# A change to a kernel

A Trainium2 kernel in raw Bass. Each change is traced through the code before it is run; then its result is given, and at the end why.

## The inputs

From the reference program:

~~~python
kernel_name = 'mk_hybrid_d1_jaxref_r8_f18a81'
~~~

The reference program's inputs, by name, type and shape:

~~~text
L0_attn_a_hidden_states: float32 [1, 2048, 256]
L0_attn_a_Wq_idx: float32 [256, 256]
L0_attn_a_bq_idx: float32 [256]
L0_attn_a_Wk_idx: float32 [256, 256]
L0_attn_a_bk_idx: float32 [256]
L0_attn_a_idx_w: float32 [4]
L0_attn_a_w_ctrl: float32 [256]
L0_attn_a_b_ctrl: float32 []
L0_attn_a_Wq: float32 [256, 3072]
L0_attn_a_W_dkv: float32 [256, 128]
L0_attn_a_kv_norm_w: float32 [64]
L0_attn_a_W_ukv: float32 [64, 4096]
L0_attn_a_Wo: float32 [2048, 256]
L0_attn_b_w_dkv: float32 [128, 256]
L0_attn_b_w_q: float32 [256, 256]
L0_attn_b_w_uk: float32 [256, 128]
L0_attn_b_w_uv: float32 [256, 128]
L0_attn_b_w_o: float32 [256, 256]
L0_ffn_gate_w: float32 [256, 8]
L0_ffn_w1: float32 [8, 256, 224]
L0_ffn_w2: float32 [8, 224, 256]
L0_ffn_w3: float32 [8, 256, 224]
L0_ffn_sw1: float32 [256, 224]
L0_ffn_sw2: float32 [224, 256]
L0_ffn_sw3: float32 [256, 224]
L0_ffn_expert_bias: float32 [8]
~~~

## The kernel

This version passes the check below. Parts that the changes do not touch are left out, as marked.

~~~python
from contextlib import ExitStack
import concourse.bass as bass
from concourse import mybir
F32 = mybir.dt.float32
F32R = mybir.dt.float32r
BF16 = mybir.dt.bfloat16
U32 = mybir.dt.uint32
I32 = mybir.dt.int32
ALU = mybir.AluOpType
ACT = mybir.ActivationFunctionType
AX = mybir.AxisListType
P = 128
S = 2048
D = 256
NT = S // P
KC = D // P
CH = 512
NCH = S // CH
LN_EPS = 1e-5
NEG = -1.0e9
HA, DN, DR, DV, RANK = 16, 128, 64, 128, 64
# ... lines 22 to 24 left out
GH = 4
LAG, FLIP_AT, SCORES_BY, Y_AT, PROJECT_AT = 3, 0.4, 0.75, (0.1, 0.3), 1 + 3e-6
SCALE_A = 1.0 / float(DN + DR) ** 0.5
HB = 16
DHB = D // HB
SLOPE = 0.0625
KVB = 128
SCALE_B = float(DHB) ** -0.5
R_LO, R_HI2, R_ALIBI, R_MAX = 16, 32, 48, 49
HIDE = -1.0e30
E, HID, TOPK = 8, 224, 2
EE = E + 1
HH = HID // 2
SLOTS = TOPK * S // P + E
# ... lines 39 to 50 left out
        self.eng, self.sem, self.n = eng, sem, 0
# ... lines 52 to 60 left out
    def sb(self, name, shape, dt=F32):
        return self.enter_context(self.nc.sbuf_tensor(f"{self.tag}_{name}", shape, dt))
    def sem(self, name):
        self.used.append(self.enter_context(self.nc.semaphore(f"{self.tag}_{name}")))
        return self.used[-1]
# ... lines 66 to 73 left out
def layernorm(nc, tag, x, xT, bank, ident, mean, rstd):
    DEEP = 4
    with Phase(nc, tag) as phase:
        sb, sem = phase.sb, phase.sem
# ... lines 78 to 81 left out
        xn = [sb(f"xn{p}", [P, D]) for p in range(DEEP)]
# ... lines 83 to 89 left out
        with nc.Block() as block:
            @block.vector
            def _(dve):
                with dve.Fori(0, NT // DEEP) as i:
                    for p in range(DEEP):
                        at = bass.ds(i * DEEP + p, 1)
# ... lines 96 to 112 left out
                with dve.Fori(0, NT // DEEP) as i:
                    for p in range(DEEP):
                        t = i * DEEP + p
# ... lines 116 to 119 left out
            def _(act):
                act.wait_ge(var_ready, 1)
                nc.scalar.activation(std[:], var[:], ACT.Sqrt).then_inc(std_ready, 1)
                act.sem_inc(stored, DEEP)
                with act.Fori(0, NT // DEEP) as i:
                    for p in range(DEEP):
                        t = i * DEEP + p
                        act.wait_ge(turned, t + 1 + DEEP)
                        nc.scalar.activation(xT[:, :, bass.ds(t * P, P)],
# ... lines 129 to 131 left out
            def _(pe):
                pe.sem_inc(turned, DEEP)
                with pe.Fori(0, NT // DEEP) as i:
                    for p in range(DEEP):
                        t = i * DEEP + p
                        pe.wait_ge(xn_ready, t + 1)
                        pe.wait_ge(stored, t + 1)
                        for c in range(KC):
                            last = nc.tensor.transpose(bank[p][:, c * P:(c + 1) * P], xn[p][:, c * P:(c + 1) * P],
                                                       ident[:])
                        last.then_inc(turned, 1)
def index_mask(nc, arg, x, xT, bank, const, bias, empty, filled, sent):
    with Phase(nc, "ix") as phase:
        sb, sem = phase.sb, phase.sem
# ... lines 146 to 156 left out
        with Phase(nc, "ixp") as inner:
# ... lines 158 to 163 left out
            zeros = sbi("zeros", [P, SLOTS // 4, D])
# ... lines 165 to 179 left out
            with nc.Block() as block:
                @block.sync
                def _(sp):
# ... lines 183 to 195 left out
                    for n in range(4):
                        sp.dma_start(sent[n * SLOTS // 4 * P:(n + 1) * SLOTS // 4 * P, :].rearrange("(n p) d -> p n d", p=P),
# ... lines 198 to 204 left out
                def _(pe):
                    pe.wait_ge(loaded, LOADS * 16)
                    for n in range(HI * NCH):
# ... lines 208 to 210 left out
                        for k in range(KC):
                            last = nc.tensor.matmul(bank[n % 4][:], w_k[:, k, h, :, :].rearrange("p a d -> p (a d)"),
                                                    xT[:, k, c * CH:(c + 1) * CH], start=k == 0, stop=k == KC - 1)
# ... lines 214 to 230 left out
                def _(dve):
# ... lines 232 to 236 left out
                    nc.vector.tensor_reduce(pooled[:], xT[:], AX.X, ALU.add).then_inc(pooled_ready, 1)
# ... lines 238 to 278 left out
        for g in range(NT // GT):
            index_scores(nc, f"ixs{g}", g, xT, bank, w_q, b_q, q_stack, k_stack, k_lo, qs, relu, weight, scores, high, low)
            index_threshold(nc, f"ixt{g}", g, bank, const, scores, kth, masked, junk_act, row, flag, aim, shift,
                            places, best, pick, bad_row, unsolved, top, bias, empty, filled)
def index_scores(nc, tag, g, xT, bank, w_q, b_q, q_stack, k_stack, k_lo, qs, relu, weight, scores, high, low):
    with Phase(nc, tag) as phase:
        sem = phase.sem
# ... lines 286 to 297 left out
        with nc.Block() as block:
            @block.gpsimd
            def _(pool):
                pool.wait_ge(low_done, HI * QC)
                def stage(t, p):
                    pool.wait_ge(dotted, (t + 1) * NCH * HI)
                    nc.gpsimd.tensor_copy(qs[p][:], q_stack[:, :, slice(t * P, t * P + P) if isinstance(t, int) else
                                                            bass.ds(t * P, P)].bitcast(F32)).then_inc(staged, 1)
# ... lines 306 to 314 left out
                for t in range(2):
                    stage(t, t)
                with pool.Fori(0, GT // 2 - 1) as i:
                    for p in range(2):
                        join(i * 2 + p)
                        stage(i * 2 + p + 2, p)
# ... lines 321 to 323 left out
            def _(pe):
                pe.sem_inc(dotted, NCH * HI * 2)
                for n in range(HI * QC):
                    h, c = divmod(n, QC)
                    for k in range(KC):
                        last = nc.tensor.matmul(bank[n][:], w_q[:, k, h, :, :].rearrange("p a d -> p (a d)"),
                                                xT[:, k, g * GT * P + c * CH:g * GT * P + (c + 1) * CH],
# ... lines 331 to 391 left out
def index_threshold(nc, tag, g, bank, const, scores, kth, masked, junk_act, row, flag, aim, shift, places, best, pick,
# ... lines 393 to 395 left out
    with Phase(nc, tag) as phase:
        sem = phase.sem
# ... lines 398 to 405 left out
        with nc.Block() as block:
# ... lines 407 to 425 left out
            def _(pe):
                pe.wait_ge(bad_ready, 1)
                nc.tensor.matmul(bank[7][:, 0:1], const["mean"][:], bad_row[:], start=True, stop=True).then_inc(summed, 1)
            @block.vector
            def _(dve):
# ... lines 431 to 582 left out
                for j in range(GT):
                    t = g * GT + j
                    diag = bias[:, TRI[t + 1] - P:TRI[t + 1]]
                    step(tensor(diag, diag, const["causal"][:], ALU.min))
# ... lines 587 to 594 left out
def prepare_a(nc, arg, x, xT, bank, const, k_hi, k_lo, c_stack, w_all, w_out, nowhere, rope, xT_rows):
    with Phase(nc, "pa") as phase:
        sb, sem = phase.sb, phase.sem
# ... lines 598 to 631 left out
        with nc.Block() as block:
            @block.sync
            def _(sp):
# ... lines 635 to 649 left out
                sp.dma_start(xT_rows, xT[:]).then_inc(x_in, 16)
# ... lines 651 to 653 left out
            def _(pe):
                pe.wait_ge(dkv_in, 16)
                for t in range(NT):
                    for k in range(KC):
                        last = nc.tensor.matmul(bank[t // 4][:, t % 4 * P:(t % 4 + 1) * P], xT[:, k, t * P:(t + 1) * P],
# ... lines 659 to 676 left out
                for t in range(NT):
                    last = nc.tensor.transpose(bank[t // 4][:, t % 4 * P:(t % 4 + 1) * P], keys[:, t, :], const["ident"][:])
# ... lines 679 to 681 left out
                for t in range(NT):
                    last = nc.tensor.matmul(bank[4][0:RANK, 0:P], keys[:, t, 0:RANK], const["mean"][:],
# ... lines 684 to 686 left out
                for h in range(HA):
                    last = nc.tensor.matmul(bank[5][:, 0:D], mean_c[:], w_out[0:RANK, h, :], start=h == 0, stop=h == HA - 1)
                last.then_inc(mean_done, 1)
            @block.scalar
            def _(act):
# ... lines 692 to 704 left out
                for n in range(HA // 2):
                    act.wait_ge(absorbed, 4 + n + 1)
                    nc.scalar.activation(w_out[:, 2 * n:2 * n + 2, :], bank[4 + n % 4].rearrange("p (a n) -> p a n", a=2),
# ... lines 708 to 751 left out
def attention_a(nc, arg, x, xT, bank, const, k_hi, k_lo, c_stack, bias, empty, filled, w_all, w_out, nowhere, rope, xT_rows):
# ... lines 753 to 757 left out
    RING = 4
    with Phase(nc, "aa") as phase:
        sb, sem = phase.sb, phase.sem
# ... lines 761 to 765 left out
        prob = [[sb(f"prob0{h}", [P, S - P])[:] for h in range(GH)],
                [xT[:, h, :] for h in range(KC)] + [sb(f"prob1{h}", [P, S])[:] for h in range(KC, GH)]]
# ... lines 768 to 773 left out
        inv = [sb(f"inv{p}", [P, GH]) for p in range(2)]
# ... lines 775 to 796 left out
        score_bank, turn_bank, out_bank = bank[0:2], bank[2:2 + RING], bank[6]
        y_bank = q_bank = bank[7]
        def plan(t, left, scored, flipped, queried):
            todo = []
            for j in range(t + 1):
                todo.append((j / (t + 1), ("turn", j)))
                todo.append(((j + LAG) / (t + 1) + 2e-6, ("weigh", j)))
            if left:
                todo += [(Y_AT[pair], ("y", pair)) for pair in range(GH // 2)]
            if scored:
                n = GH * chunks[(t + 1) % NT]
                for k in range(n):
                    todo.append(((k + 0.5) / n * SCORES_BY, ("score", *divmod(k, chunks[(t + 1) % NT]))))
            if flipped:
                todo.append((FLIP_AT, ("flip",)))
            if queried:
                todo.append((PROJECT_AT, ("project",)))
            return [what for _, what in sorted(todo, key=lambda one: one[0])]
# ... lines 815 to 828 left out
        with nc.Block() as block:
# ... lines 830 to 857 left out
            def _(pe):
# ... lines 859 to 869 left out
                def flip(i, t):
# ... lines 871 to 873 left out
                    for h in range(GH):
                        last = nc.tensor.transpose(q_bank[:, h * P:(h + 1) * P], q_nat[:, h, :], const["ident"][:])
# ... lines 876 to 888 left out
                def turn(i, t, j):
# ... lines 890 to 893 left out
                    for h in range(GH):
                        last = nc.tensor.transpose(turn_bank[(TB[t] + j) % RING][:, h * P:(h + 1) * P],
                                                   prob[t % 2][h][:, j * P:(j + 1) * P], const["ident"][:])
                    last.then_inc(turned, 1)
                def weigh(i, t, j):
                    g, n = i * NT + t, i * TN + TB[t] + j
                    out, ring = out_bank, (TB[t] + j) % RING
# ... lines 901 to 907 left out
                def leave(i, t, pair):
# ... lines 909 to 913 left out
                    for h in range(2 * pair, 2 * pair + 2):
                        head = i * GH + h
                        last = nc.tensor.matmul(y_bank[:, h % 2 * D:(h % 2 + 1) * D], out_t[:, h * P:(h + 1) * P],
                                                w_out[:, head if isinstance(head, int) else bass.ds(head, 1), :],
# ... lines 918 to 950 left out
            def _(act):
# ... lines 952 to 970 left out
                def split_turned(i, t, j):
# ... lines 972 to 974 left out
                    nc.scalar.activation(pt_hi[(TB[t] + j) % RING][:], turn_bank[(TB[t] + j) % RING], ACT.Copy).then_inc(pt_hi_done, 1)
                def keep(i, t):
# ... lines 977 to 979 left out
                    nc.scalar.activation(out_t[:], out_bank, ACT.Copy).then_inc(kept, 1)
# ... lines 981 to 1002 left out
            def _(dve):
# ... lines 1004 to 1022 left out
                def split_turned(i, t, j):
# ... lines 1024 to 1026 left out
                    nc.vector.tensor_tensor(pt_lo[ring][:], turn_bank[(TB[t] + j) % RING], pt_hi[ring][:].bitcast(F32),
                                            ALU.subtract).then_inc(pt_lo_done, 1)
                def invert(i, t):
# ... lines 1030 to 1032 left out
                    nc.vector.reciprocal(inv[t % 2][:], total[t % 2][:]).then_inc(total_turned, 1)
                    dve.wait_ge(total_turned, g + 1)
                    nc.vector.tensor_scalar(inv[t % 2][:], inv[t % 2][:], filled[:, t:t + 1], None,
                                            ALU.mult).then_inc(inv_done, 1)
                def add(i, t, pair):
# ... lines 1038 to 1040 left out
                    for h in range(2 * pair, 2 * pair + 2):
                        dve.wait_ge(x_added, g * GH + h + 4 * GH)
                        nc.vector.scalar_tensor_tensor(out=x[:, t, :], in0=y_bank[:, h % 2 * D:(h % 2 + 1) * D],
                                                       scalar=inv[t % 2][:, h:h + 1], in1=x[:, t, :],
# ... lines 1045 to 1074 left out
def prepare_b(nc, arg, xT, bank, stash, values):
    with Phase(nc, "pb") as phase:
        sb, sem = phase.sb, phase.sem
# ... lines 1078 to 1089 left out
        RING = 4
        FIRST_Q, FIRST_K, FIRST_V, ALL = NCH, NCH + KC * NCH, NCH + 2 * KC * NCH, NCH + 2 * KC * NCH + NT // 2
        with nc.Block() as block:
# ... lines 1093 to 1098 left out
                for n in range(2 * KC):
                    name, m = "qk"[n // KC], n % KC
                    sp.wait_ge(lo_done, NCH * (n + 1))
                    for which in ("_hi", "_lo"):
                        sp.dma_start(stash[name + which][m * P:(m + 1) * P, :], part[name + which][:, m, :].bitcast(F32)).then_inc(stashed, 16)
                sp.wait_ge(stashed, 2 * 2 * KC * 16)
            @block.gpsimd
            def _(pool):
                nc.gpsimd.memset(values[:, :, :, DHB:], 1.0).then_inc(ones_done, 1)
            @block.tensor
            def _(pe):
                pe.wait_ge(loaded, 4 * 16)
                for n in range(ALL):
                    if n >= RING:
                        pe.wait_ge(stored, n - RING + 1)
                    if FIRST_Q <= n - RING < FIRST_V:
                        pe.wait_ge(lo_done, n - RING - FIRST_Q + 1)
                    out = bank[n % RING]
                    if n < FIRST_Q:
                        for k in range(KC):
                            last = nc.tensor.matmul(out[:], w_dkv[:, k, :], xT[:, k, n * CH:(n + 1) * CH],
                                                    start=k == 0, stop=k == KC - 1)
                    elif n < FIRST_K:
                        m, c = divmod(n - FIRST_Q, NCH)
                        for k in range(KC):
                            last = nc.tensor.matmul(out[:], w_q[:, k, m * P:(m + 1) * P], xT[:, k, c * CH:(c + 1) * CH],
                                                    start=k == 0, stop=k == KC - 1)
                    elif n < FIRST_V:
                        m, c = divmod(n - FIRST_K, NCH)
                        pe.wait_ge(stored, NCH)
                        last = nc.tensor.matmul(out[:], w_uk[:, m * P:(m + 1) * P], c_kv[:, c * CH:(c + 1) * CH],
                                                start=True, stop=True)
                    else:
                        for j in range(2):
                            t = 2 * (n - FIRST_V) + j
                            last = nc.tensor.matmul(out[:, j * D:(j + 1) * D], c_kv[:, t * P:(t + 1) * P], w_uv[:],
                                                    start=True, stop=True)
                    last.then_inc(done, 1)
            @block.scalar
            def _(act):
                for n in range(ALL):
                    act.wait_ge(done, n + 1)
                    have = bank[n % RING][:]
                    if n < FIRST_Q:
                        into, scale = c_kv[:, n * CH:(n + 1) * CH], 1.0
                    elif n < FIRST_V:
                        m, c = divmod((n - FIRST_Q) % (KC * NCH), NCH)
                        name, scale = ("q_hi", SCALE_B) if n < FIRST_K else ("k_hi", 1.0)
                        into = part[name][:, m, c * CH:(c + 1) * CH]
                    else:
                        t = 2 * (n - FIRST_V)
                        into, scale = values[:, :, t:t + 2, 0:DHB].rearrange("p h t d -> p t h d"), 1.0
                        have = have.rearrange("p (t h d) -> p t h d", t=2, d=DHB)
                    nc.scalar.activation(into, have, ACT.Copy, scale=scale).then_inc(stored, 1)
            @block.vector
            def _(dve):
                for n in range(FIRST_Q, FIRST_V):
                    m, c = divmod((n - FIRST_Q) % (KC * NCH), NCH)
                    name, scale = ("q", SCALE_B) if n < FIRST_K else ("k", 1.0)
                    dve.wait_ge(stored, n + 1)
                    cols = slice(c * CH, (c + 1) * CH)
                    nc.vector.scalar_tensor_tensor(out=part[name + "_lo"][:, m, cols], in0=bank[n % RING][:], scalar=scale,
                                                   in1=part[name + "_hi"][:, m, cols].bitcast(F32),
# ... lines 1162 to 1167 stand in the diff
        k_stack = [sb(f"k_stack{p}", [P, S], F32R) for p in range(NB)]
        after_wide = sb("after_wide", [P, 2, P])
        after = sb("after", [P, 2, P], BF16)
        ident16 = sb("ident16", [P, P], BF16)
        same = xT
        w_out = sb("w_out", [P, KC, D])
        part_max = [sb(f"part_max{p}", [P, 2, NT]) for p in range(2)]
        row_max = [sb(f"row_max{p}", [P, NT]) for p in range(2)]
        neg_max = [sb(f"neg_max{p}", [NT, P], F32R) for p in range(2)]
        prob = [sb(f"prob{n}", [P, CH]) for n in range(4)]
# ... lines 1178 to 1188 stand in the diff
        s_ready = sem("s_ready")
        s_used = sem("s_used")
        max_ready = sem("max_ready")
        max_out = sem("max_out")
        max_in = sem("max_in")
        t_ready = sem("t_ready")
        t_taken = sem("t_taken")
        pv_done = sem("pv_done")
        kept = sem("kept")
        act_go = sem("act_go")
        buffers_set = sem("buffers_set")
        inv_done = sem("inv_done")
        o_done = sem("o_done")
        o_turned = sem("o_turned")
        o_t_done = sem("o_t_done")
# ... lines 1204 to 1209 stand in the diff
                   for c in range(NCH) for kb in range(4 * (c + 1))]
        NSU, NTU = len(S_UNITS), len(T_UNITS)
        AHEAD = 6
        ENDS = [sum(4 * (k + 1) for k in range(c + 1)) for c in range(NCH)]
        SLOTS = NTU + 1 + NCH
        def order(h):
            todo = [n % NSU for n in range(AHEAD, AHEAD + NSU) if h + 1 + n // NSU < HB]
            columns = sum(S_UNITS[n][2] for n in todo)
            steps, sent, turn_at = [], 0, None
# ... lines 1219 to 1225 stand in the diff
                    if one == NSU - 1:
                        turn_at = n + 3
                if n == turn_at:
                    steps.append(("turn",))
                if n >= 2:
                    steps.append(("weigh", n - 2))
                if n - 4 in ENDS[:-1]:
                    steps.append(("flip", ENDS.index(n - 4)))
            if turn_at is not None and turn_at >= NTU + 2:
                steps.append(("turn",))
            return steps + [("s", n) for n in todo] + [("flip", NCH - 1)]
        def slots(steps):
            return {what: n for n, what in enumerate(w for w in steps if w[0] in ("t", "turn", "flip"))}
        USUAL = order(0)
        TURN = slots(USUAL)[("turn",)]
# ... lines 1241 to 1249 stand in the diff
                                               (k_stack, 0, "k_hi"), (k_stack, R_LO, "k_hi"), (k_stack, R_HI2, "k_lo")):
                        sp.dma_start(stack[b][first:first + DHB, :].bitcast(F32), stash[name][rows, :]).then_inc(staged[b], 16)
                    sp.dma_start(v_stack[b][:], values[:, h if isinstance(h, int) else bass.ds(h, 1), :, :]).then_inc(staged[b], 16)
                def send_max(h, slot, b):
                    sp.wait_ge(t_taken, slot + 1 + 2)
                    sp.dma_start(max_rows, neg_max[b % 2][:].bitcast(F32)).then_inc(max_out, 16)
                    sp.wait_ge(max_out, h * 16 + 16)
# ... lines 1257 to 1269 stand in the diff
                with sp.Fori(0, HB // NB - 1) as i:
                    for b in range(NB):
                        h = i * NB + b
                        send_max(h + 1, h * SLOTS + 1 + TURN, (b + 1) % NB)
                        sp.wait_ge(pv_done, (h + 1) * NTU + 4)
                        stage(h + NB, b)
                for h in range(HB - NB, HB - 1):
                    send_max(h + 1, h * SLOTS + 1 + slots(order(h))[("turn",)], (h + 1) % NB)
            @block.tensor
            def _(pe):
                pe.sem_inc(pv_done, 4)
                def s_piece(h, b, n, turn):
                    t, k0, w = S_UNITS[n]
                    if n == 0:
                        pe.wait_ge(staged[b], turn * 7 * 16 + 7 * 16)
                    pe.wait_ge(s_used, h * NSU + n + 1)
                    for c in range(0, w, CH):
                        cw = min(CH, w - c)
                        diag = k0 + c + cw == (t + 1) * P
                        if diag:
                            nc.tensor.matmul(s_bank[n % 2][:, c + cw - P:c + cw], ident16[:], after[:, 0, :],
                                             start=True, stop=False, skip_group_check=True)
                        last = nc.tensor.matmul(s_bank[n % 2][:, c:c + cw], q_stack[b][0:R_MAX, t * P:(t + 1) * P],
                                                k_stack[b][0:R_MAX, k0 + c:k0 + c + cw], start=not diag, stop=True,
                                                skip_group_check=True)
                    last.then_inc(s_ready, 1)
                def turn_max(h, b, slot, bank_of):
                    pe.wait_ge(max_ready, h + 1)
                    pe.wait_ge(t_taken, slot + 1)
                    nc.tensor.transpose(bank_of[0:NT, 0:P], row_max[b % 2][:], const["ident"][:]).then_inc(t_ready, 1)
                def t_piece(h, b, n, slot, bank_of):
                    c, kb, q0, w = T_UNITS[n]
                    if n == 0:
                        pe.wait_ge(max_in, h * 16 + 16)
                    pe.wait_ge(t_taken, slot + 1)
                    diag = kb >= 4 * c
                    if diag:
                        nc.tensor.matmul(bank_of[:, 0:P], ident16[:], after[:, 1, :], start=True, stop=False,
                                         skip_group_check=True)
                    last = nc.tensor.matmul(bank_of[:, 0:w], k_stack[b][0:R_MAX + 1, kb * P:(kb + 1) * P],
                                            q_stack[b][0:R_MAX + 1, q0:q0 + w], start=not diag, stop=True,
                                            skip_group_check=True)
                    last.then_inc(t_ready, 1)
                def weigh(h, b, n, slot):
                    c, kb, q0, w = T_UNITS[n]
                    pe.wait_ge(t_taken, slot + 1 + 2)
                    if kb == 0:
                        pe.wait_ge(kept, h * NCH + c + 1)
                    at = q0 - c * CH
                    parts = [(0, P, True), (P, w, False)] if kb >= 4 * c else [(0, w, False)]
                    for first, end, stop in parts:
                        if first < end:
                            last = nc.tensor.matmul(o_bank[c % 2][0:DHB + 1, at + first:at + end], v_stack[b][:, kb, :],
                                                    prob[n % 4][:, first:end], start=kb == 0 and first == 0, stop=stop,
                                                    skip_group_check=True)
                    last.then_inc(pv_done, 1)
                def flip(h, c, slot, bank_of):
                    pe.wait_ge(kept, h * NCH + c + 3)
                    pe.wait_ge(t_taken, slot + 1)
                    for j in range(CH // P):
                        last = nc.tensor.transpose(bank_of[:, j * P:(j + 1) * P], o_rows[c % 2][:, j * P:(j + 1) * P],
                                                   const["ident"][:])
                    last.then_inc(t_ready, 1)
                def step(h, b, turn, steps):
                    place = slots(steps)
                    later = 1
                    for what in steps:
                        slot = h * SLOTS + 1 + place.get(what, 0)
                        if what[0] == "s":
                            if what[1] == 0:
                                later = 2
                            s_piece(h + later, (b + later) % NB, what[1], turn + (b + later) // NB)
                        elif what[0] == "t":
                            t_piece(h, b, what[1], slot, t_bank[(1 + b + place[what]) % 2])
                        elif what[0] == "turn":
                            turn_max(h + 1, b + 1, slot, t_bank[(1 + b + place[what]) % 2])
                        elif what[0] == "flip":
                            flip(h, what[1], slot, t_bank[(1 + b + place[what]) % 2])
                        else:
# ... lines 1349 to 1356 stand in the diff
                pe.wait_ge(same_in, 2 * NB * 16)
                for n in range(NSU):
                    s_piece(0, 0, n, 0)
                turn_max(0, 0, 0, t_bank[0])
                for n in range(AHEAD):
                    s_piece(1, 1, n, 0)
                with pe.Fori(0, HB // NB - 1) as i:
                    for b in range(NB):
# ... lines 1365 to 1391 stand in the diff
                def step(h, b, steps):
                    place = slots(steps)
                    for what in steps:
                        slot, bank_of = h * SLOTS + 1 + place.get(what, 0), t_bank[(1 + b + place.get(what, 0)) % 2]
                        if what[0] == "turn":
                            negate(b + 1, slot, bank_of)
                        elif what[0] == "flip":
                            act.wait_ge(t_ready, slot + 1)
                            act.sem_inc(act_go, 1)
                            nc.scalar.activation(o_sums[:, 4 * what[1]:4 * what[1] + 4, h if isinstance(h, int) else bass.ds(h, 1), :],
                                                 bank_of[:].rearrange("p (j d) -> p j d", d=P)[:, :, 0:DHB + 1],
                                                 ACT.Copy).then_inc(t_taken, 1)
                        elif what[0] == "weigh":
                            if what[1] + 1 in ENDS:
                                c = ENDS.index(what[1] + 1)
                                act.wait_ge(pv_done, h * NTU + ENDS[c] + 4)
                                nc.scalar.activation(o_rows[c % 2][0:DHB + 1, :], o_bank[c % 2][0:DHB + 1, :], ACT.Copy).then_inc(kept, 1)
                        elif what[0] == "t":
                            n = what[1]
                            w = T_UNITS[n][3]
                            act.wait_ge(t_ready, slot + 1)
                            act.wait_ge(pv_done, h * NTU + n + 1)
                            nc.scalar.activation(prob[n % 4][:, 0:w], bank_of[:, 0:w], ACT.Exp).then_inc(t_taken, 1)
                negate(0, 0, t_bank[0])
                with act.Fori(0, HB // NB - 1) as i:
                    for b in range(NB):
                        step(i * NB + b, b, USUAL)
                for h in range(HB - NB, HB):
# ... lines 1420 to 1432 stand in the diff
                    nc.vector.memset(part_max[p][:], -BIG).then_inc(buffers_set, 1)
                    nc.vector.memset(o_rows[p][:], 0.0).then_inc(buffers_set, 1)
                dve.wait_ge(buffers_set, 4)
                dve.sem_inc(s_used, 2)
                def maxima(h, b, first, last):
                    for n in range(first, last):
                        t, k0, w = S_UNITS[n]
                        dve.wait_ge(s_ready, h * NSU + n + 1)
                        nc.vector.tensor_reduce(part_max[b % 2][:, k0 // (2 * CH), t:t + 1], s_bank[n % 2][:, 0:w],
                                                AX.X, ALU.max).then_inc(s_used, 1)
                    if last == NSU:
                        dve.wait_ge(s_used, h * NSU + NSU + 2)
                        nc.vector.tensor_tensor(row_max[b % 2][:], part_max[b % 2][:, 0, :], part_max[b % 2][:, 1, :],
                                                ALU.max).then_inc(max_ready, 1)
                def step(h, b, steps):
                    later = 1
                    for what in steps:
                        if what[0] == "s":
                            if what[1] == 0:
                                later = 2
                            maxima(h + later, b + later, what[1], what[1] + 1)
                maxima(0, 0, 0, NSU)
                maxima(1, 1, 0, AHEAD)
                with dve.Fori(0, HB // NB - 1) as i:
                    for b in range(NB):
# ... lines 1458 to 1474 stand in the diff
        sb, sem = phase.sb, phase.sem
        gate_w = sb("gate_w", [P, KC, E])
        prior = sb("prior", [P, E])
        before = sb("before", [P, P])
        number = sb("number", [P, SLOTS])
        top = sb("top", [P, NT])
        prob = sb("prob", [P, NT, E])
        biased = sb("biased", [P, NT, E])
        better = sb("better", [P, E, NT, E])
        rank = sb("rank", [P, NT, E])
        chosen = sb("chosen", [P, NT, E])
        total = sb("total", [P, NT, E])
        so_far = [sb(f"so_far{n}", [P, NT, E]) for n in range(2)]
        tiles = sb("tiles", [P, E])
        ends = [sb(f"ends{n}", [P, E]) for n in range(2)]
        place = sb("place", [P, NT, E])
        pick = sb("pick", [P, NT, E])
        part = sb("part", [P, NT, E])
        row = sb("row", [P, NT])
        passed = sb("passed", [P, SLOTS, E])
        expert = sb("expert", [P, SLOTS])
        gate_in = sem("gate_in")
        loaded = sem("loaded")
        logits_done = sem("logits_done")
        dve_step = sem("dve_step")
        shifted = sem("shifted")
        exp_done = sem("exp_done")
        chosen_done = sem("chosen_done")
        counted = sem("counted")
        with nc.Block() as block:
            @block.sync
            def _(sp):
                sp.dma_start(gate_w[:], arg["gate_w"].rearrange("(c p) e -> p c e", p=P)).then_inc(gate_in, 16)
                sp.dma_start(prior[:], arg["expert_bias"].partition_broadcast(P)).then_inc(gate_in, 16)
                sp.dma_start(before[:], arg["before"]).then_inc(gate_in, 16)
                sp.dma_start(number[:], arg["slot_number"].partition_broadcast(P)).then_inc(gate_in, 16)
                if load:
                    for c in range(KC):
                        rows = slice(c * P, (c + 1) * P)
                        for n, (routed, shared) in enumerate((("w1", "sw1"), ("w3", "sw3"))):
                            cols = slice(n * HID, (n + 1) * HID)
                            sp.dma_start(w13[:, c, 0:E, cols],
                                         arg[routed][:, rows, :].rearrange("e p f -> p e f")).then_inc(loaded, 16)
                            sp.dma_start(w13[:, c, E, cols], arg[shared][rows, :]).then_inc(loaded, 16)
                    for c in range(2):
                        rows = slice(c * HH, (c + 1) * HH)
                        sp.dma_start(w2[:, c, 0:E, :],
                                     arg["w2"][:, rows, :].rearrange("e p f -> p e f")).then_inc(loaded, 16)
                        sp.dma_start(w2[:, c, E, :], arg["sw2"][rows, :]).then_inc(loaded, 16)
                    sp.wait_ge(loaded, 12 * 16)
            @block.tensor
            def _(pe):
                pe.wait_ge(gate_in, 4 * 16)
                for t in range(NT):
                    for k in range(KC):
                        last = nc.tensor.matmul(bank[7][:, t * E:(t + 1) * E], xT[:, k, t * P:(t + 1) * P],
                                                gate_w[:, k, :], start=k == 0, stop=k == KC - 1)
                last.then_inc(logits_done, 1)
                pe.wait_ge(chosen_done, 1)
                nc.tensor.matmul(bank[6][:, 0:NT * E], before[:], chosen[:].rearrange("p t e -> p (t e)"),
                                 start=True, stop=True).then_inc(counted, 1)
                nc.tensor.matmul(bank[5][:, 0:NT * E], const["mean"][:], chosen[:].rearrange("p t e -> p (t e)"),
                                 start=True, stop=True).then_inc(counted, 1)
# ... lines 1538 to 1542 left out
            def _(dve):
# ... lines 1544 to 1618 left out
                shape = [P, SLOTS, E]
# ... lines 1620 to 1625 left out
def experts(nc, tag, arg, x, xT, bank, const, mean, rstd, w13, w2, load, sent, done, store=None):
    with Phase(nc, tag) as phase:
        sb, sem = phase.sb, phase.sem
        slot = sb("slot", [P, TOPK, NT], U32)
        gate = sb("gate", [P, TOPK, NT])
        owner = sb("owner", [P, SLOTS], U32)
        route(nc, tag + "g", arg, xT, bank, const, rstd, w13, w2, load, slot, gate, owner)
        ALL = NT + SLOTS
# ... lines 1634 to 1659 left out
        up_bank, turn_bank, y_bank, flip_bank = bank[0:2], bank[2:4], bank[4:6], bank[6:8]
# ... lines 1661 to 1678 left out
        with nc.Block() as block:
            @block.gpsimd
            def _(pool):
                for k in range(TOPK * NT):
                    t, m = divmod(k, TOPK)
                    pool.wait_ge(routed_ready, k + 1)
                    nc.gpsimd.indirect_dma_start(sent, bass.IndirectOffsetOnAxis(ap=slot[:, m, t:t + 1], axis=0),
# ... lines 1686 to 1690 left out
                for n in range(4):
                    pool.wait_ge(stored[n], SLOTS // 4 * 16)
# ... lines 1693 to 1700 left out
            def _(sp):
                def fetch(i, n):
                    sp.wait_ge(flipped, i * 4 + n - NT + 1)
                    sp.dma_start(rows_in[n][:], sent[rows(i, n), :]).then_inc(loaded[n], 16)
# ... lines 1705 to 1719 left out
            def _(pe):
# ... lines 1721 to 1730 left out
                def flip(i, n, tile):
                    pe.wait_ge(loaded[n], (i - NT // 4) * 16 + 16)
                    pe.wait_ge(xs_done, tile + 1)
                    for c in range(KC):
                        last = nc.tensor.transpose(flip_bank[n % 2][:, c * P:(c + 1) * P], rows_in[n][:, c * P:(c + 1) * P],
                                                   const["ident"][:])
# ... lines 1737 to 1744 left out
                def turn(n, tile):
                    pe.wait_ge(h_done, tile + 1 + 2)
                    pe.wait_ge(h_t_done, tile + 1)
                    for c in range(2):
                        last = nc.tensor.transpose(turn_bank[n % 2][0:HH, c * P:(c + 1) * P],
                                                   h[n % 2][:, c * HH:(c + 1) * HH], const["ident"][:])
# ... lines 1751 to 1778 left out
            def _(act):
                act.sem_inc(xs_done, 2)
                act.sem_inc(h_t_done, 2)
                def place(i, n, tile, shared):
                    if shared:
# ... lines 1784 to 1786 left out
                        have = xT[:, :, at]
# ... lines 1788 to 1792 left out
                def step(i, n, like):
# ... lines 1794 to 1801 left out
                    if there(like, 2):
                        act.wait_ge(turned, tile - 2 + 1 + 2)
                        act.wait_ge(down_done, tile - 2 + 1)
                        nc.scalar.activation(h_t[n % 2][:], turn_bank[n % 2][0:HH, 0:2 * P].rearrange("p (c n) -> p c n", c=2),
# ... lines 1806 to 1849 left out
def program(nc, arg, out):
    with ExitStack() as ctx:
        def sb(name, shape, dt=F32, scope=None):
            return (scope or ctx).enter_context(nc.sbuf_tensor(name, shape, dt))
        psum = ctx.enter_context(nc.psum_tensor("psum", [P, 8 * CH], F32))
        bank = [psum[:, n * CH:(n + 1) * CH] for n in range(8)]
        pair = [psum[:, n * 2 * CH:(n + 1) * 2 * CH] for n in range(2)]
        x = sb("x", [P, NT, D])
        xT = sb("xT", [P, KC, S])
        const = {"ident": sb("ident", [P, P]), "causal": sb("causal", [P, P], BF16), "mean": sb("mean", [P, P])}
        causal_wide = sb("causal_wide", [P, P])
        mean, rstd = sb("row_mean", [P, NT]), sb("row_rstd", [P, NT])
        sent = nc.dram_tensor("sent", (SLOTS * P, D), F32, kind="Internal").ap()
        done = nc.dram_tensor("done", (SLOTS * P, D), F32, kind="Internal").ap()
        x_in = ctx.enter_context(nc.semaphore("x_in"))
        with nc.Block() as block:
            @block.sync
            def _(sp):
                sp.dma_start(x[:], arg["hidden"].rearrange("(t p) d -> p t d", p=P)).then_inc(x_in, 16)
                sp.dma_start(const["ident"][:], arg["ident"]).then_inc(x_in, 16)
# ... lines 1870 to 1872 left out
            def _(dve):
                nc.vector.memset(const["mean"][:], 1.0 / S)
                dve.wait_ge(x_in, 3 * 16)
                nc.vector.tensor_copy(const["causal"][:], causal_wide[:])
        layernorm(nc, "ln1", x, xT, bank, const["ident"], mean, rstd)
        with ExitStack() as a:
# ... lines 1879 to 1881 left out
            index_mask(nc, arg, x, xT, bank, const, bias, empty, filled, sent)
# ... lines 1883 to 1886 left out
            w_out = sb("wa_out", [P, HA, D], F32, a)
# ... lines 1888 to 1890 left out
            prepare_a(nc, arg, x, xT, bank, const, k_hi, k_lo, c_stack, w_all, w_out, nowhere, rope, xT_rows)
            attention_a(nc, arg, x, xT, bank, const, k_hi, k_lo, c_stack, bias, empty, filled, w_all, w_out, nowhere, rope,
# ... lines 1893 to 1895 left out
        layernorm(nc, "ln2", x, xT, bank, const["ident"], mean, rstd)
        experts(nc, "f1", arg, x, xT, bank, const, mean, rstd, w13, w2, load=True, sent=sent, done=done)
        layernorm(nc, "ln3", x, xT, bank, const["ident"], mean, rstd)
        stash = {name: nc.dram_tensor(f"stash_{name}", (D, S), F32, kind="Internal").ap()
                 for name in ("q_hi", "q_lo", "k_hi", "k_lo")}
        with ExitStack() as b:
            values = sb("values", [P, HB, NT, DHB + 1], F32, b)
            prepare_b(nc, arg, xT, bank, stash, values)
            max_rows = nc.dram_tensor("max_rows", (NT, P), F32, kind="Internal").ap()
            attention_b(nc, arg, x, xT, pair, bank, const, stash, max_rows, values)
        layernorm(nc, "ln4", x, xT, bank, const["ident"], mean, rstd)
        experts(nc, "f2", arg, x, xT, bank, const, mean, rstd, w13, w2, load=False, sent=sent, done=done, store=out)
def kernel(**inputs):
# ... lines 1909 to 1915 left out
    lay = {
# ... lines 1917 to 1925 left out
        "b_uv_T": a[B + "w_uv"].T, "b_o_T": a[B + "w_o"].T,
# ... lines 1927 to 1938 left out
    lay["ident"] = np.eye(P, dtype=np.float32)
    lay["before"] = np.where(row < col, 1.0, 0.0).astype(np.float32)
    lay["slot_number"] = np.arange(SLOTS, dtype=np.float32)
# ... lines 1942 to 1944 left out
    lay["b_same"] = np.stack([np.stack([ones, zeros]), np.stack([np.float32(SLOPE) * np.arange(S, dtype=np.float32), ones])],
                             axis=1)
    nc = bacc.Bacc("TRN2", target_bir_lowering=False, num_devices=1)
    arrays, arg = {}, {}
# ... lines 1949 to 1951 left out
        arg[name] = nc.dram_tensor(f"in_{name}", value.shape, mybir.dt.from_np(value.dtype), kind="ExternalInput").ap()
# ... lines 1953 to 1956 left out
~~~

## The check

Each version is built for the chip and then run in the instruction-level simulator with its race detector on. The run must end, and the outputs must be finite and agree with the reference within bounds. A version can fail by a data race, a semaphore race, a deadlock, NaN or inf, wrong values, a read of memory that it has not written, or a refusal by the build. The simulator fills memory that was never written with NaN and refuses most reads of bytes that still belong to an earlier tile.

## Change 1, to the kernel above

~~~diff
--- before.py
+++ after.py
@@ -1162,6 +1162,7 @@
                                                    op0=ALU.mult, op1=ALU.subtract).then_inc(lo_done, 1)
 def attention_b(nc, arg, x, xT, bank2, bank, const, stash, max_rows, values):
     NB = 4
+    DEEP = 4
     with Phase(nc, "ab") as phase:
         sb, sem = phase.sb, phase.sem
         q_stack = [sb(f"q_stack{p}", [P, S], F32R) for p in range(NB)]
@@ -1178,11 +1179,13 @@
         v_stack = [sb(f"v_stack{p}", [P, NT, DHB + 1]) for p in range(NB)]
         o_rows = [sb(f"o_rows{p}", [P, CH]) for p in range(2)]
         o_sums = sb("o_sums", [P, NT, HB, DHB + 1])
-        inv = [sb(f"inv{p}", [P, HB, 1]) for p in range(2)]
-        o = [sb(f"o{p}", [P, D]) for p in range(2)]
-        o_t = [sb(f"o_t{p}", [P, KC, P]) for p in range(2)]
+        inv = [sb(f"inv{p}", [P, HB, 1]) for p in range(DEEP)]
+        o = [xT[:, 0, p * D:(p + 1) * D] for p in range(DEEP)]
+        o_t = [xT[:, 1, p * D:(p + 1) * D].rearrange("p (c n) -> p c n", c=KC) for p in range(DEEP)]
         consts_in = sem("consts_in")
+        same_loaded = sem("same_loaded")
         same_set = sem("same_set")
+        w_out_in = sem("w_out_in")
         same_in = sem("same_in")
         after_set = sem("after_set")
         staged = [sem(f"staged{p}") for p in range(NB)]
@@ -1204,6 +1207,7 @@
         out_done = sem("out_done")
         x_done = sem("x_done")
         s_bank, t_bank, o_bank = bank2, bank[4:6], bank[6:8]
+        turn_bank, out_bank = bank[0:DEEP], bank[DEEP:2 * DEEP]
         S_UNITS = [(t, 2 * CH * n, min(2 * CH, (t + 1) * P - 2 * CH * n))
                    for t in reversed(range(NT)) for n in range((t + 8) // 8)]
         T_UNITS = [(c, kb, max(c * CH, kb * P), (c + 1) * CH - max(c * CH, kb * P))
@@ -1219,7 +1223,7 @@
             for n in range(NTU + 2):
                 if n < NTU:
                     steps.append(("t", n))
-                while len(todo) > (2 if h + 2 < HB else 0) and sent < columns * (n + 1) / (NTU + 2):
+                while len(todo) > (1 if h + 2 < HB else 0) and sent < columns * (n + 1) / (NTU + 2):
                     one = todo.pop(0)
                     sent += S_UNITS[one][2]
                     steps.append(("s", one))
@@ -1241,9 +1245,9 @@
         with nc.Block() as block:
             @block.sync
             def _(sp):
-                sp.dma_start(same[0:2, :, :], arg["b_same"]).then_inc(consts_in, 16)
+                sp.dma_start(same[0:2, :, :], arg["b_same"]).then_inc(same_loaded, 16)
                 sp.dma_start(after_wide[:], arg["b_after"]).then_inc(consts_in, 16)
-                sp.dma_start(w_out[:], arg["b_o_T"].rearrange("(c p) n -> p c n", p=P)).then_inc(consts_in, 16)
+                sp.dma_start(w_out[:], arg["b_o_T"].rearrange("(c p) n -> p c n", p=P)).then_inc(w_out_in, 16)
                 def stage(h, b):
                     rows = slice(h * DHB, (h + 1) * DHB) if isinstance(h, int) else bass.ds(h * DHB, DHB)
                     for stack, first, name in ((q_stack, 0, "q_hi"), (q_stack, R_LO, "q_lo"), (q_stack, R_HI2, "q_hi"),
@@ -1257,13 +1261,14 @@
                     sp.dma_start(q_stack[b][R_MAX:R_MAX + 1, :].bitcast(F32),
                                  max_rows.rearrange("t q -> (t q)").unsqueeze(0)).then_inc(max_in, 16)
                     sp.wait_ge(max_in, h * 16 + 16)
-                for h in range(NB - 1):
-                    stage(h, h)
+                stage(0, 0)
                 sp.wait_ge(same_set, 2)
                 for b in range(NB):
                     for stack in (q_stack, k_stack):
                         sp.dma_start(stack[b][R_ALIBI:R_MAX + 1, :].bitcast(F32),
                                      stack[NB - 1][0:2, :].bitcast(F32)).then_inc(same_in, 16)
+                for h in range(1, NB - 1):
+                    stage(h, h)
                 sp.wait_ge(same_in, 2 * NB * 16)
                 stage(NB - 1, NB - 1)
                 send_max(0, 0, 0)
@@ -1349,8 +1354,10 @@
                             weigh(h, b, what[1], h * SLOTS + 1 + place[("t", what[1])])
                 def out_tile(t):
                     pe.wait_ge(o_t_done, t + 1)
+                    if t >= DEEP:
+                        pe.wait_ge(x_done, t - DEEP + 1)
                     for c in range(KC):
-                        last = nc.tensor.matmul(o_bank[t % 2][:, 0:D], o_t[t % 2][:, c, :], w_out[:, c, :],
+                        last = nc.tensor.matmul(out_bank[t % DEEP][:, 0:D], o_t[t % DEEP][:, c, :], w_out[:, c, :],
                                                 start=c == 0, stop=c == KC - 1)
                     last.then_inc(out_done, 1)
                 pe.wait_ge(after_set, 2)
@@ -1365,27 +1372,28 @@
                         step(i * NB + b, b, i, USUAL)
                 for h in range(HB - NB, HB):
                     step(h, h % NB, h // NB, order(h))
-                pe.wait_ge(t_taken, HB * SLOTS + 2)
-                for t in range(NT):
-                    p = t % 2
-                    pe.wait_ge(o_done, t + 1)
+                pe.wait_ge(w_out_in, 16)
+                pe.wait_ge(t_taken, HB * SLOTS + 1 + 2)
+                pe.wait_ge(s_used, HB * NSU + 2)
+                for t in range(NT + 2):
+                    if t < NT:
+                        pe.wait_ge(o_done, t + 1)
+                        if t >= DEEP:
+                            pe.wait_ge(o_t_done, t - DEEP + 1)
+                        for c in range(KC):
+                            last = nc.tensor.transpose(turn_bank[t % DEEP][:, c * P:(c + 1) * P],
+                                                       o[t % DEEP][:, c * P:(c + 1) * P], const["ident"][:])
+                        last.then_inc(o_turned, 1)
                     if t >= 2:
-                        pe.wait_ge(x_done, t - 1)
-                    for c in range(KC):
-                        last = nc.tensor.transpose(t_bank[p][:, c * P:(c + 1) * P], o[p][:, c * P:(c + 1) * P],
-                                                   const["ident"][:])
-                    last.then_inc(o_turned, 1)
-                    if t:
-                        out_tile(t - 1)
-                out_tile(NT - 1)
+                        out_tile(t - 2)
             @block.scalar
             def _(act):
                 act.sem_inc(t_taken, 2)
                 act.sem_inc(kept, 2)
-                act.wait_ge(consts_in, 3 * 16)
-                act.wait_ge(buffers_set, 4)
+                act.wait_ge(same_loaded, 16)
                 for n, stack in enumerate((q_stack, k_stack)):
                     nc.scalar.activation(stack[NB - 1][0:2, :], same[0:2, n, :], ACT.Copy).then_inc(same_set, 1)
+                act.wait_ge(buffers_set, 4)
                 def negate(b, slot, bank_of):
                     act.wait_ge(t_ready, slot + 1)
                     nc.scalar.activation(neg_max[b % 2][:], bank_of[0:NT, 0:P], ACT.Copy, scale=-1.0).then_inc(t_taken, 1)
@@ -1420,13 +1428,13 @@
                     step(h, h % NB, order(h))
                 for t in range(NT):
                     act.wait_ge(o_turned, t + 1)
-                    if t >= 2:
-                        act.wait_ge(out_done, t - 1)
-                    nc.scalar.activation(o_t[t % 2][:], t_bank[t % 2][:, 0:D].rearrange("p (c n) -> p c n", c=KC),
+                    if t >= DEEP:
+                        act.wait_ge(out_done, t - DEEP + 1)
+                    nc.scalar.activation(o_t[t % DEEP], turn_bank[t % DEEP][:, 0:D].rearrange("p (c n) -> p c n", c=KC),
                                          ACT.Copy).then_inc(o_t_done, 1)
             @block.vector
             def _(dve):
-                dve.wait_ge(consts_in, 3 * 16)
+                dve.wait_ge(consts_in, 16)
                 nc.vector.tensor_copy(after[:], after_wide[:]).then_inc(after_set, 1)
                 nc.vector.tensor_copy(ident16[:], const["ident"][:]).then_inc(after_set, 1)
                 for p in range(2):
@@ -1458,17 +1466,20 @@
                         step(i * NB + b, b, USUAL)
                 for h in range(HB - NB, HB):
                     step(h, h % NB, order(h))
-                dve.wait_ge(t_taken, HB * SLOTS + 1 + 2 - 1)
-                for t in range(NT + 2):
-                    p = t % 2
+                dve.wait_ge(t_taken, HB * SLOTS + 1 + 2)
+                for t in range(NT + 3):
+                    p = t % DEEP
                     if t < NT:
                         nc.vector.reciprocal(inv[p][:], o_sums[:, t, :, DHB:]).then_inc(inv_done, 1)
-                    if t >= 2:
-                        dve.wait_ge(out_done, t - 1)
-                        nc.vector.tensor_tensor(x[:, t - 2, :], x[:, t - 2, :], o_bank[p][:, 0:D], ALU.add).then_inc(x_done, 1)
+                    if t >= 3:
+                        dve.wait_ge(out_done, t - 2)
+                        nc.vector.tensor_tensor(x[:, t - 3, :], x[:, t - 3, :], out_bank[(t - 3) % DEEP][:, 0:D],
+                                                ALU.add).then_inc(x_done, 1)
                     if t < NT:
                         dve.wait_ge(inv_done, t + 1)
-                        nc.vector.tensor_tensor(o[p][:].rearrange("p (h d) -> p h d", d=DHB), o_sums[:, t, :, 0:DHB],
+                        if t >= DEEP:
+                            dve.wait_ge(o_turned, t - DEEP + 1)
+                        nc.vector.tensor_tensor(o[p].rearrange("p (h d) -> p h d", d=DHB), o_sums[:, t, :, 0:DHB],
                                                 inv[p][:].to_broadcast([P, HB, DHB]), ALU.mult).then_inc(o_done, 1)
 def route(nc, tag, arg, xT, bank, const, rstd, w13, w2, load, slot, gate, owner):
     with Phase(nc, tag) as phase:
~~~

### Trace

1. Hunks in order.
   - `DEEP = 4` is added.
   - `inv` grows to four buffers. `o` and `o_t` become views of `xT[:, 0, ...]` and `xT[:, 1, ...]`.
   - New semaphores are `same_loaded` and `w_out_in`.
   - `turn_bank` is banks 0–3 and `out_bank` is banks 4–7.
   - `order` holds back one score unit instead of two.
   - SP: the `same` and `w_out` loads get their own semaphores, and `stage(1,1)` and `stage(2,2)` move after the `same_in` copies.
   - PE tail: four-deep ring, new waits on `w_out_in`, `t_taken` and `s_used`, and `out_tile` trails by two.
   - ACT: waits on `same_loaded`, with `buffers_set` moved later; the tail is four deep.
   - DVE: `consts_in` at 16, a changed `t_taken` wait, and the add trails by three.

2. `consts_in`. After the change only the `after_wide` load increments it, so its total is 16. The DVE waits for 16 and then reads `after_wide`. `const["ident"]` dates from an earlier block. No other wait on `consts_in` remains. Closed.

3. `same`. ACT waits `same_loaded` at 16, one DMA with its full increment, then writes `stack[NB - 1][0:2, :]` for q and k and raises `same_set` to 2. SP waits 2 before its copies. The removed `consts_in` wait also covered `w_out`; only `out_tile` on PE reads that, and PE now has `pe.wait_ge(w_out_in, 16)`. `o_rows` is memset by DVE and written by ACT only after `act.wait_ge(buffers_set, 4)`, which still stands before `negate`. Closed.

4. Staging order. Do `stage(1,1)` and `stage(2,2)` collide with the in-flight `same_in` copies? The copies write rows 48–49 of each stack and read rows 0–1 of stack 3. The stages write rows 0–47 of stacks 1 and 2. They are disjoint. `stage(3,3)` overwrites the source rows only after `sp.wait_ge(same_in, 2 * NB * 16)` = 128, which is 8 copies of 16. PE waits for 128 too, before its first `s_piece`. Each `stage` makes 3+3+1 = 7 DMAs, matching `7 * 16`. Closed.

5. `order`. Units: `T_UNITS` has 4+8+12+16 = 40, so NTU = 40. `S_UNITS` has 8·2 + 8·1 = 24, so NSU = 24. `ENDS` = [4, 12, 24, 40]. `SLOTS` = 40+1+4 = 45. For h = 0, `todo` is 6..23, 0..5. Unit 23 is the eighteenth entry, so the smaller hold-back, which affects only the end of the list, does not move `turn_at`. PE and DVE walk the same list, so the s order agrees. Units left over are appended before the last flip, so none is lost.

6. `s_used`. DVE does 24+6 units up front, 24 in each of steps 0–13, and 18 in step 14 (only 6..23 satisfy `h + 1 + n // NSU < HB`). The sum is 30+336+18 = 384. With `dve.sem_inc(s_used, 2)` the total is 386. The new wait `HB * NSU + 2` is 384+2 = 386. Reached, and it covers the DVE reads of banks 0–3 before the tail reuses them.

7. `t_taken`. The new waits are `pe.wait_ge(t_taken, HB * SLOTS + 1 + 2)` and the same expression on DVE: 720+3 = 723. Is 723 ever reached? Every increment is on ACT:
   - `act.sem_inc(t_taken, 2)`: 2.
   - `negate(0, 0, t_bank[0])`: 1.
   - Each head: one per "t" (40), one per "flip", one per "turn" through `negate`.

8. Flips per head. `n - 4 in ENDS[:-1]` with n up to 41 hits n = 8, 16 and 28, giving 3, plus the final `("flip", NCH - 1)`: 4.

9. Turns per head. In `order(0)`, unit 23 occurs once, `turn_at` is set once, and one turn is emitted. For h = 14 `todo` is 6..23 with hold-back 0; unit 23 is popped late, and the turn is emitted either inside the loop or by `turn_at >= NTU + 2`, again once. For h = 15, `h + 1 + n // NSU < HB` reads 16 < 16, which is false for every n. `todo` is empty, `turn_at` stays None, and there is no turn.

10. Sum by hand. Heads 0–14 give 15·45 = 675. Head 15 gives 40+4 = 44. With the 3 at the start the total is 675+44+3 = 722. ACT executes heads 0–11 in the `Fori` (3 trips of 4) and heads 12–15 after it, so no head is added or skipped. The removed lines waited for `HB * SLOTS + 2` = 722 on PE and `HB * SLOTS + 1 + 2 - 1` = 722 on DVE. The dropped `- 1` stood for the turn that the last head lacks.

11. Could any later increment supply the missing one? After its heads ACT runs the output loop, whose first instruction is `act.wait_ge(o_turned, t + 1)` and whose activation increments `o_t_done`, not `t_taken`. SP, PE and DVE only wait on `t_taken`. So PE stops at 723 with 722 present, and DVE stops at 723 likewise. ACT waits for `o_turned`, which PE never raises. None can move.

12. Does another fault come before that point? Earlier PE waits on `t_taken` use `slot + 1` and `slot + 1 + 2`; for head 15 its last slot is 675+1+43 = 719, and the flip there waits 720, which is reachable. `send_max` stops at h = 14 inside `range(HB - NB, HB - 1)`. The xT views have no access before the tail, and `same` is read long before. Nothing found in the main loop.

13. The tail itself. `out_tile(t)` overwrites its bank after `x_done` reaches t − 3. The DVE overwrites `o[t % 4]` after `o_turned` reaches t − 3, and ACT overwrites `o_t` after `out_done` reaches t − 3. These are consistent, but the code is not reached.

14. Weighing. The one fault is certain on every schedule: two engines wait for 723 on a semaphore that ends at 722. The forecast is a hang at the start of attention B's output stage, before any output is written.

Verdict before the run: it deadlocks (chance of passing: 2 in 100).

### Result

The version deadlocked.

~~~text
DeadlockException: Deadlock detected!
simulate(): machine quiescent with 20 timeline(s) still parked — deadlock:
  core 0 I-20639: parked on SemWait { wait: SyncWait { sync_type: semaphore, id: 110, ant_name: Some("ab_t_taken"), wait_mode: sem_ge_imm, wait_value: Some(723), wait_reg: None }, receive_overhead_ns: 12 }
  core 0 I-22719: parked on SemWait { wait: SyncWait { sync_type: semaphore, id: 124, ant_name: Some("ab_o_turned"), wait_mode: sem_ge_imm, wait_value: Some(1), wait_reg: None }, receive_overhead_ns: 8 }
  core 0 I-23403: parked on SemWait { wait: SyncWait { sync_type: semaphore, id: 110, ant_name: Some("ab_t_taken"), wait_mode: sem_ge_imm, wait_value: Some(723), wait_reg: None }, receive_overhead_ns: 7 }
[cut]
~~~

## Trying a fix

Steps 7 to 11 found this fault. PE and DVE, likely I-20639 and I-23403, are parked on `ab_t_taken` for 723, while its increments end at 722; ACT is likely the timeline parked on `ab_o_turned` for 1. The list is cut. Both waits need the real total.

~~~diff
--- before.py
+++ after.py
@@ -1374,5 +1374,5 @@
                     step(h, h % NB, h // NB, order(h))
                 pe.wait_ge(w_out_in, 16)
-                pe.wait_ge(t_taken, HB * SLOTS + 1 + 2)
+                pe.wait_ge(t_taken, HB * SLOTS + 2)
                 pe.wait_ge(s_used, HB * NSU + 2)
                 for t in range(NT + 2):
@@ -1467,5 +1467,5 @@
                 for h in range(HB - NB, HB):
                     step(h, h % NB, order(h))
-                dve.wait_ge(t_taken, HB * SLOTS + 1 + 2)
+                dve.wait_ge(t_taken, HB * SLOTS + 2)
                 for t in range(NT + 3):
                     p = t % DEEP
~~~

The total 722 is reached by the last flip, so both waits pass and still cover every ACT read of banks 4 to 7 and every write of `o_sums`. The risk is the tail, which now runs for the first time: its rings are four deep, and each reuse of `turn_bank`, `out_bank`, `o` and `o_t` waits for the count of tile t - 4. PE trails by two and DVE by three without a cycle of waits, so a second fault seems unlikely. Chance of passing: 93 in 100.

The patched version passed the check.

The run confirms that 722 is reached and that the tail completes in the simulator; the patched version was not run on a chip. The patch cures the fault: both waits ask for the full count, and no order beyond that is added. Nothing of the change is given up except the two raised counts, and the printed code shows no other place to mend. The split load semaphores, the moved staging and the four-deep rings passed together, and none was tested alone.

## Why change 1 failed

A wait for a count can pass only if the increments issued without it reach that count. The rule comes from the code's arithmetic and the run. Before the change both waits asked for the exact total: PE as `HB * SLOTS + 2`, DVE as `HB * SLOTS + 1 + 2 - 1`.

A chip would hang too (not run): the Trainium skill's page on debugging hangs lists an unsatisfiable set of semaphore waits as a cause.

The trace in hindsight. The forecast was right. Steps 7 to 11 decided it, step 9 above all, which finds that the last head has no turn.

The recounts of these steps hold, as do NTU 40, NSU 24, `SLOTS` 45, the 386 of step 6 and the last slot 719 of step 12.

The patched version's pass settles, for the simulator, the doubts of steps 2 to 6 and 13: it keeps the split load semaphores, the moved staging, the smaller hold-back and the four-deep tail, and it runs the tail that the deadlock had hidden.

To carry over. When a change rewrites a wait on a semaphore's final count, sum the increments over every trip and give the last trip its own count; here the last head has no turn, so a formula of slots per head promises one increment too many.
